# A change to a kernel

A Trainium2 kernel in raw Bass for eight cores. Each change is traced through the code before it is run; then its result is given, and at the end why.

## The inputs

From the reference program:

~~~python
kernel_name = 'mk_macaron_d1_jaxref_1024_dc22c5'
~~~

The reference program's inputs, by name, type and shape, before any split over the cores:

~~~text
L0_attn_x: float32 [2, 8192, 1024]
L0_attn_w_disp: float32 [1024, 256]
L0_attn_b_disp: float32 [256]
L0_attn_w_val: float32 [1024, 1024]
L0_attn_b_val: float32 [1024]
L0_attn_rel_pos_emb: float32 [32, 16]
L0_attn_w_state: float32 [16, 16]
L0_attn_b_state: float32 [16]
L0_attn_w_strain: float32 [16, 16]
L0_attn_b_strain: float32 [16]
L0_attn_w_state_i: float32 [16, 16]
L0_attn_w_state_j: float32 [16, 16]
L0_attn_w_pos: float32 [16, 16]
L0_attn_w_bond_out: float32 [16, 1]
L0_attn_b_bond_out: float32 [1]
L0_attn_w_damage: float32 [16, 16]
L0_attn_b_damage: float32 [16]
L0_attn_w_damage_out: float32 [16, 1]
L0_attn_b_damage_out: float32 [1]
L0_attn_w_cproj: float32 [1024, 1024]
L0_attn_b_cproj: float32 [1024]
L0_ffn_W1: float32 [1024, 4096]
L0_ffn_b1: float32 [4096]
L0_ffn_quantum_phases: float32 [4096]
L0_ffn_quantum_weights_real: float32 [4096]
L0_ffn_quantum_weights_imag: float32 [4096]
L0_ffn_W2: float32 [4096, 1024]
L0_ffn_b2: float32 [1024]
~~~

## The kernel

This version passes the check below. Parts that the changes do not touch are left out, as marked.

~~~python
import math
import numpy as np
import concourse.bass as bass
import concourse.mybir as mybir
from concourse.bass import AP
from concourse.bass_utils import run_bass_kernel_spmd
F32 = mybir.dt.float32
F32R = mybir.dt.float32r
AF = mybir.ActivationFunctionType
AL = mybir.AluOpType
AX = mybir.AxisListType
B, T, C = 2, 8192, 1024
NH, BD, HS, DELTA = 16, 16, 64, 32
# ... lines 14 to 16 left out
NCHUNK, CH = 4, 512
NJT, JT = 4, 128
HB, HALO = 64, 62
XS = HB + CH
QS = XS // 2
TCOL = HALO + CH
KC = C // 128
NU = 32
SLOT = 7 * 512
SROW = NH * 128
# ... lines 27 to 40 left out
class Marks:
# ... lines 42 to 47 left out
    def up(self, name, point=0, by=1):
        self.now[name] = self.now.get(name, 0) + by
        self.table[name, point] = self.now[name]
        return self.sem(name), by
    def dma(self, name, point=0):
        return self.up(name, point, 16)
    def at(self, name, point=0):
        return self.sem(name), self.table[name, point] if self.known else 1
# ... lines 56 to 64 left out
def program(nc, M):
    up, dma, at = M.up, M.dma, M.at
# ... lines 67 to 79 left out
    scratch = nc.dram_tensor("scratch", [NJT * 128 * SROW], F32, kind="Internal")
# ... lines 81 to 85 left out
    wr = SA("wr", 3 * SLOT)
# ... lines 87 to 100 left out
    ones_r = nc.alloc_sbuf_tensor("ones_r", [128, 128], F32R).ap()
    ones_f = SA("ones_f", 128)
    e_rep = SA("e_rep", 32)
    trig, tr_k = SA("trig", 96), SA("tr_k", 96)
    tr_s, tr_c, th = (trig[:, i * 32:(i + 1) * 32] for i in range(3))
    tr_m = tr_k[:, 0:32]
    warm = SA("warm", 2)
    rcol = SA("rcol", 5)
    lnt = SA("lnt", 3 * QS)
    sums = SA("sums", 64)
    ARENA = 32256
    arena = SA("arena", ARENA)
    arena_r = nc.alloc_sbuf_tensor_at(
        "arena_r", [128, ARENA], F32R,
        offset=nc.lookup_mloc(sb["arena"]).addr)
    arena_r, sb["arena_r"] = arena_r.ap(), arena_r
    O_Q, O_LNB, O_H, O_SIN = 0, 4 * 4 * QS, 8064, 10368
    O_MEAN, O_RSTD = 13824, 13824 + XS
    O_S1, O_S5, O_U2, O_U3 = (14976 + i * QS for i in range(4))
    O_ACTS = (16128, 24192)
    O_PRE_B, O_PRE_D, O_ACT_B, O_ACT_D = 0, 2048, 4096, 6144
    O_DISP, O_SQ, O_INVC = 0, 2 * TCOL, 4 * TCOL
    O_WTM, O_WSH = (0, 2048), (4096, 6144)
# ... lines 124 to 129 stand in the diff
    def ar_r(off, n):
        return arena_r[:, off:off + n]
    def grid(name, width, off, *dims):
        return AP(sb[name], off, [[width, 128]] + [list(d) for d in dims])
    def agrid(off, *dims):
        return grid("arena", ARENA, off, *dims)
    def agrid_r(off, *dims):
        return grid("arena_r", ARENA, off, *dims)
    ps = [nc.alloc_psum_tensor("ps%d" % i, [128, 512], F32).ap() for i in range(8)]
    def half_of(key):
        return QS if key[0] in ("a", "ln1", "ln2") and key[1] == 0 else CH // 2
    def x_off(key, kk):
        return kk * XS + (0 if half_of(key) == QS else HB)
    def x_of(key, kk):
        o = x_off(key, kk)
        return x_b[:, o:o + 2 * half_of(key)]
    def x_main(kk):
        return x_b[:, kk * XS + HB:(kk + 1) * XS]
    def xn_of(key, kk):
        o = O_XN + x_off(key, kk)
        return ar(o, 2 * half_of(key))
    def xn_main(kk):
        return ar(O_XN + kk * XS + HB, CH)
    def lnb(kk, which, n):
# ... lines 154 to 159 stand in the diff
        if p[0] == "a":
            return 4 * ((g + 1) % 2)
        return 4 * (((g + 1) if g >= 28 and p[1] < NCHUNK - 1 else g) % 2)
    def before(p, g):
        return (p, g - 1) if g > 0 else (("b", p[1] - 1), NU - 1) if p[0] == "a" and p[1] else None
    def hidden(p, g):
        f, b, r = UNITS[g]
        return O_H + (r % 2) * 2 * XS
    def rhs(p, g, typ, kt):
        nh = half_of(p)
        f, b, r = UNITS[g]
        base = O_Q if f == "f1" else O_ACTS[b % 2]
        return ar(base + typ * 4 * QS + kt * nh, nh)
    def f1_index(b, r):
        return UNITS.index(("f1", b, r))
    def sh3(off, at0, n, shift=0):
        return agrid(off + at0 + shift, (TCOL, 2), (1, n))
    def halves(off):
        return agrid(off, (CH, 2), (1, CH))
    def val(j, lo, n):
        return ar(O_VAL + j * C + lo, n)
    def vals(j, lo, n):
        return ar(O_VALS + j * C + lo, n)
    def wblock(off, n):
        return wr[:, off:off + n]
    QPR = ((BD_STATE, O_QB), (BD_STRAIN, O_PB), (BD_DAMAGE, O_RB))
    W_DISP = 3584
    W_VAL = [5632 + 512 * i for i in range(10)] + [512 * i for i in range(6)]
    W_CP = [3584, 4608, 2048, 5632, 6656, 7680, 8704, 9728]
    ORDER = (0, 2, 1, 3)
    VT = [(n, j) for n in range(2) for j in range(NJT)]
    VBANK = (0, 1, 3, 1, 0, 2, 3, 6)
    def val_steps(d):
        d0, first, count = (0, 16, 16) if d < 16 else (16, 32, 8)
        lo = min(count, -(-count * (d - d0) // 15))
        hi = min(count, -(-count * (d - d0 + 1) // 15))
        return [((first + k) // 8, (first + k) % 8) for k in range(lo, hi)]
    VAL_END = [max([d for d in range(DELTA) if (t, KC - 1) in val_steps(d)], default=-1)
               for t in range(8)]
    def in_place(key):
        return key[0] == "ln1" and key[1] > 0
    QC = CH // 2
    def folded(key):
# ... lines 203 to 208 stand in the diff
    def tensor_program(pe):
        def stats(key, base):
            nh = half_of(key)
            for kk in ((0, 6, 7) if folded(key) else range(KC)):
                if kk == 0 and folded(key):
                    pe.wait_ge(*at("sum_x", key))
                else:
                    pe.wait_ge(*at("cast_a" if cast_on_act(key, kk) else "cast_d", (key, kk)))
                for half in range(2):
                    pe.matmul(ps[base + half][:, 0:nh], ones_r,
                              lnb(kk, 0, 2 * nh)[:, half * nh:(half + 1) * nh],
                              start=(kk == 0), stop=(kk == KC - 1))
                if kk == 0 and folded(key):
                    pe.wait_ge(*at("sum_q", key))
                else:
                    pe.wait_ge(*at("square", (key, kk)))
                for half in range(2):
                    mm = pe.matmul(ps[base + 2 + half][:, 0:nh], ones_r,
                                   lnb(kk, 1, 2 * nh)[:, half * nh:(half + 1) * nh],
# ... lines 228 to 244 stand in the diff
            f, b, r = UNITS[g]
            nh, w0, s = half_of(p), slot_of(p, g) * SLOT, set_of(p, g)
            first = f == "f1" and b == 0 and r == 0
            def product(a, typ, bank, opens, signal):
                for kt in range(4):
                    mm = pe.matmul(ps[bank][:, 0:nh], wr[:, w0 + a * 512 + kt * 128:
                                                         w0 + a * 512 + (kt + 1) * 128],
                                   rhs(p, g, typ, kt), start=(opens and kt == 0),
                                   stop=(kt == 3), skip_group_check=not opens)
                mm.then_inc(*up(signal, (p, g)))
            def activations(typ):
                if first:
                    ln = ("ln1" if p[0] == "a" else "ln3", p[1])
                    pe.wait_ge(*at("xn", (ln, typ)))
            if part in ("all", "p1"):
                pe.wait_ge(*at("w%d" % slot_of(p, g), (p, g)))
                if f == "f2":
                    pe.wait_ge(*at("act_t", (p, f1_index(b, 3))))
                if p[0] == "a" and p[1] == 0 and g < 2:
                    if g == 1:
                        pe.wait_ge(*at("var", (("ln1", 0), 1)))
                elif p[0] == "a" and g < 2:
                    pe.wait_ge(*at("dve_out", (("b", p[1] - 1), 30 + g)))
                elif p[0] == "b" and g == 0:
                    pe.wait_ge(*at("x_att", (p[1], 1, KC - 2)))
                elif p[0] == "b" and g == 1:
                    pe.wait_ge(*at("var", (("ln3", p[1]), 0)))
# ... lines 272 to 283 left out
            if part in ("all", "rest"):
                if p[0] == "b" and g < 2:
                    pe.wait_ge(*(at("x_att", (p[1], 1, KC - 1)) if g == 0 else
                                 at("var", (("ln3", p[1]), 1))))
# ... lines 288 to 307 left out
        def val_mm(c, t, kk):
# ... lines 309 to 324 left out
            mm = pe.matmul(bank, xn_main(kk)[:, j * 128:(j + 1) * 128],
                           wblock(W_VAL[n * 8 + kk], 512), start=(kk == 0), stop=(kk == KC - 1))
            if kk == KC - 1:
                mm.then_inc(*up("val_mm", (c, t)))
        def estimates(c, j):
            if j >= 2:
                pe.wait_ge(*at("shifted", (c, j - 2)))
            else:
                pe.wait_ge(*at("logit", (c, 3)))
            for i in range(4):
                mm = pe.matmul(ps[j % 2][:, i * 128:(i + 1) * 128],
                               ar(O_EST[i] + j * 128, 128),
                               perm_s[:, (i // 2) * 128:(i // 2 + 1) * 128], start=True, stop=True)
            mm.then_inc(*up("est_mm", (c, j)))
        def turn(c, j, q):
            pe.wait_ge(*at("rd%d%d" % (j % 2, q), (c, j)))
            if (j, q) >= (0, 2):
                jj, qq = (j, q - 2) if q >= 2 else (j - 1, q + 2)
                pe.wait_ge(*at("wbl", (c, jj, qq)))
            for i in range(4):
                tr = pe.transpose(ps[2 + q % 2][:, i * 128:(i + 1) * 128],
                                  ar(O_WSH[j % 2] + (4 * q + i) * 128, 128), iden_s)
            tr.then_inc(*up("sh_t", (c, j, q)))
        def banded(c, j, q):
            bank = ps[4 + (j % 2) * 2 + q // 2]
            pe.wait_ge(*at("wbl", (c, j, q)))
            if q == 0:
                pe.wait_ge(*at("vs%d" % j, c))
            if q % 2 == 0 and j >= 2:
                pe.wait_ge(*at("att", (c, j - 2, q // 2)))
            for i in range(0, 4, 2):
                for b, src in ((0, vals), (1, val)):
                    for odd in range(2):
                        h = 4 * q + i + odd
                        col = ((h // 2) % 4) * 128 + b * 64
                        mm = pe.matmul(bank[odd * 64:(odd + 1) * 64, col:col + 64],
                                       src(j, h * 64, 64),
                                       ar(O_WBL[q % 2] + (i + odd) * 128 + b * 64, 64),
                                       start=True, stop=True)
            mm.then_inc(*up("band_mm", (c, j, q)))
# ... lines 365 to 368 left out
        for c in range(NCHUNK):
# ... lines 370 to 375 left out
            def disp(mi, kk):
                pe.wait_ge(*at("xn2", (c, kk)))
                mm = pe.matmul(ps[mi], wblock(W_DISP + kk * 256 + mi * 128, 128), xn_main(kk),
                               start=(kk == 0), stop=(kk == KC - 1))
                if kk == KC - 1:
                    mm.then_inc(*up("disp_mm", (c, mi)))
            def qpr(i, mi):
                pe.wait_ge(*at("disp_done", (c, mi)))
                pe.matmul(ps[2 + 2 * i + mi], QPR[i][0], ar(O_DISP + mi * TCOL + HALO, CH),
# ... lines 385 to 396 left out
            if c == 0:
                for mi in range(2):
                    for kk in range(KC):
                        mm = pe.matmul(ps[2 + mi][:, 0:HALO],
# ... lines 401 to 403 left out
                    mm.then_inc(*up("disp_mm", ("h", mi)))
                for i, (w, dst) in enumerate(QPR):
# ... lines 406 to 416 left out
            row = O_RSTD + 2 * half_of(key) - CH
            for j in range(NJT):
                mm = pe.matmul(ps[1][:, j:j + 1], arena[0:1, row + j * 128:row + (j + 1) * 128],
                               warm[0:1, 0:1], start=True, stop=True)
            if c == 0:
                mm = pe.matmul(ps[1][0:HB, 4:5], arena[0:1, O_RSTD:O_RSTD + HB], warm[0:1, 0:1],
                               start=True, stop=True)
            mm.then_inc(*up("rcol_mm", c))
# ... lines 425 to 427 left out
            for mi in range(2):
                pe.wait_ge(*at("state", (c, mi)))
                pe.matmul(ps[2 + mi], BD_SI, ar(O_ST + mi * TCOL + HALO, CH), start=True,
                          stop=True).then_inc(*up("si_mm", (c, mi)))
            for mi in range(2):
                pe.matmul(ps[4 + mi], BD_SJ, ar(O_ST + mi * TCOL + HALO, CH), start=True,
# ... lines 434 to 441 left out
            for d in range(DELTA):
# ... lines 443 to 450 left out
                for half in range(2):
                    i = half * 2 + hi
                    gb, gd = grp ^ (2 * half), grp ^ 1 ^ (2 * half)
                    pe.matmul(ps[i][32 * gb:32 * gb + 32, 0:CH], mast_b[:, 3 - dd:35 - dd],
                              act_b[:, half, :], start=(dd == 0), stop=(dd == 3))
                    mm = pe.matmul(ps[4 + i][32 * gd:32 * gd + 32, 0:CH],
                                   mast_d[:, 3 - dd:35 - dd], act_d[:, half, :],
                                   start=(dd == 0), stop=(dd == 3))
                mm.then_inc(*up("logit_mm", (c, d)))
                for t, kk in val_steps(d):
                    val_mm(c, t, kk)
            for kk in range(KC):
                val_mm(c, 5, kk)
            pe.wait_ge(*at("val_out", (c, 4)))
            estimates(c, 0)
            estimates(c, 1)
            for kk in range(KC):
                val_mm(c, 6, kk)
                if kk == 3:
                    estimates(c, 2)
            estimates(c, 3)
            for kk in range(KC):
                val_mm(c, 7, kk)
            if c == 0:
                for n in range(2):
                    for kk in range(KC):
                        mm = pe.matmul(ps[4 + n][0:HB, 0:512], ar(O_XN + kk * XS, HB),
                                       wblock(W_VAL[n * 8 + kk], 512), start=(kk == 0),
                                       stop=(kk == KC - 1))
# ... lines 480 to 493 stand in the diff
                        pe.wait_ge(*at("x_att", (c, half, mo - 2) if mo >= 2 else (c, 0, mo + 6)))
                    for kk in range(KC):
                        mm = pe.matmul(ps[mo % 2][:, 0:QC], wblock(W_CP[mo] + kk * 128, 128),
                                       ar(O_ATT + kk * CH + half * QC, QC), start=(kk == 0),
                                       stop=(kk == KC - 1))
# ... lines 499 to 504 stand in the diff
            unit(("b", c), 0, "p2")
            unit(("b", c), 0, "rest")
            unit(("b", c), 1, "rest")
            p = ("b", c)
            for g in range(2, NU):
                if g == 28 and c < NCHUNK - 1:
                    pe.wait_ge(*at("dve_out", (p, 26)))
                    pe.wait_ge(*at("snap5", (p, 26)))
                    stats(("ln1", c + 1), 0)
                unit(p, g)
    def vector_program(v):
        def done(op):
            op.then_inc(*up("dve_step", "s"))
            v.wait_ge(*M.last("dve_step"))
        def combine_weights(p, g):
            w0 = slot_of(p, g) * SLOT
            def blk(i):
                return wr[:, w0 + i * 512:w0 + (i + 1) * 512]
            v.wait_ge(*at("w%d" % slot_of(p, g), (p, g)))
            done(v.tensor_add(blk(S1), blk(S3), blk(A22)))
            v.tensor_sub(blk(S3), blk(A11), blk(S3))
            done(v.tensor_sub(blk(S2), blk(S1), blk(A11)))
            v.tensor_sub(blk(S4), blk(A12), blk(S2)).then_inc(*up("s_done", (p, g)))
        def average(key, half, base):
            nh = half_of(key)
            v.wait_ge(*at("sums", (key, half if key[0] == "ln3" else KC - 1)))
            done(v.tensor_copy(ar(O_MEAN + half * nh, nh), ps[base + half][:, 0:nh]))
        def variance(key, half, base):
            nh = half_of(key)
            mean, ta = ar(O_MEAN + half * nh, nh), lnt[:, half * QS:half * QS + nh]
            done(v.tensor_mul(ta, mean, mean))
            v.scalar_tensor_tensor(ta, ps[base + 2 + half][:, 0:nh], EPS, ta, AL.add,
                                   AL.subtract).then_inc(*up("var", (key, half)))
        def moments(key, half, base):
            average(key, half, base)
            variance(key, half, base)
        def root(key, half):
            nh = half_of(key)
# ... lines 543 to 548 left out
        def quarter(key, typ, row):
            nh = half_of(key)
            return (agrid(O_Q + typ * 4 * QS, (nh, 4), (1, nh)),
                    agrid(row + (typ % 2) * nh, (0, 4), (1, nh)))
        def centre(key, typ):
            nh = half_of(key)
# ... lines 555 to 562 left out
        def combine_xn(key, typ):
            nh = half_of(key)
# ... lines 565 to 576 left out
        def ln_piece(key, i, base):
            if i == 0:
                moments(key, 0, base)
                if in_place(key):
                    moments(key, 1, base)
# ... lines 582 to 584 left out
                if not in_place(key):
                    moments(key, 1, base)
# ... lines 587 to 600 left out
        def cast(key, kk):
            n = 2 * half_of(key)
            v.tensor_copy(lnb(kk, 0, n), x_of(key, kk)).then_inc(*up("cast_d", (key, kk)))
        def fold_x(key, kk):
            nh = half_of(key)
# ... lines 606 to 610 left out
            total = lnf(0, 0, n)
# ... lines 612 to 617 left out
            if last:
                v.tensor_copy(lnb(0, 0, n), lnf(0, 0, n)).then_inc(*up("sum_x", key))
        def fold_q(key, kk):
            n, last = 2 * half_of(key), kk == 5
            for k in ((0, 1) if kk == 1 else (kk,)):
                v.wait_ge(*at("square", (key, k)))
            done(v.tensor_add(lnf(0, 1, n), lnf(0, 1, n), lnf(kk, 1, n)))
            if last:
                v.tensor_copy(lnb(0, 1, n), lnf(0, 1, n)).then_inc(*up("sum_q", key))
# ... lines 627 to 636 left out
        def hidden_tail(p, g):
            f, b, r = UNITS[g]
            n, h = 2 * half_of(p), hidden(p, g)
# ... lines 640 to 645 left out
        def combine_acts(p, g):
            f, b, r = UNITS[g]
            nh = half_of(p)
# ... lines 649 to 655 left out
        def unit(p, g):
            f, b, r = UNITS[g]
            nh, s = half_of(p), set_of(p, g)
# ... lines 659 to 712 left out
        v.tensor_copy(ones_r, ones_f).then_inc(*up("dve_setup"))
        key = ("ln1", 0)
        for kk in range(KC):
# ... lines 716 to 724 left out
        for c in range(NCHUNK):
# ... lines 726 to 728 left out
            nh = half_of(key)
# ... lines 730 to 749 left out
            row = O_RSTD + 2 * nh - CH
            def displaced(point, mi, n, bank, factor, at0):
                dst = ar(O_DISP + mi * TCOL + at0, n)
                v.wait_ge(*at("disp_mm", (point, mi)))
                done(v.tensor_mul(dst, bank, ar(factor, n)))
                v.tensor_scalar_add(dst, dst, bdisps[:, mi:mi + 1]).then_inc(
                    *up("disp_done", (point, mi)))
            for mi in range(2):
                displaced(c, mi, CH, ps[mi], row, HALO)
# ... lines 759 to 765 left out
            else:
                for i, (w, dst) in enumerate(QPR):
                    op = v.tensor_copy(sh3(dst, 0, HALO), carry[:, i * 2 * HALO:(i + 1) * 2 * HALO]
# ... lines 769 to 771 left out
            for mi in range(2):
                m0 = mi * TCOL
                v.wait_ge(*at("qpr", (c, 0, mi)))
                for i, sft in enumerate((1, 2, 4, 8, 16)):
# ... lines 776 to 791 left out
            for mi in range(2):
                v.wait_ge(*at("si_mm", (c, mi)))
                v.tensor_sub(ar(O_BV + mi * CH, CH), ps[2 + mi],
                             ar(O_PB + mi * TCOL + HALO, CH)).then_inc(*up("bv", (c, mi)))
            for mi in range(2):
                v.wait_ge(*at("sj_mm", (c, mi)))
                pcol = ar(O_PB + mi * TCOL + HALO, CH)
# ... lines 799 to 816 left out
            for i, (w, dst) in enumerate(QPR):
                op = v.tensor_copy(carry[:, i * 2 * HALO:(i + 1) * 2 * HALO]
                                   .rearrange("p (m t) -> p m t", m=2), sh3(dst, CH, HALO))
            op.then_inc(*up("carried", c))
            v.wait_ge(*at("gelu_d", (c, DELTA - 1)))
            for wi in range(2):
                v.memset(ar(O_WTM[wi], SROW), 0.0).then_inc(*up("wtm_zero", (c, wi)))
            for i in ORDER:
                est = ar(O_EST[i], CH)
                v.wait_ge(*at("sig", (c, i)))
                op = v.scalar_tensor_tensor(est, ar(O_SIG + i * CH, CH), -10.0, est, AL.mult, AL.add)
# ... lines 828 to 831 left out
            def shift(j):
# ... lines 833 to 835 left out
                if j >= 2:
                    v.wait_ge(*at("shifted", (c, j - 2)))
# ... lines 838 to 849 left out
                op.then_inc(*up("shifted", (c, j)))
            def weights(j):
# ... lines 852 to 858 left out
                if j > 0:
                    v.wait_ge(*at("w_norm", (c, j - 1)))
                done(v.reciprocal(sums[:, 48:64], sums[:, 32:48]))
                if j >= 2:
                    v.wait_ge(*at("wr%d" % (j - 2), c))
                else:
                    v.wait_ge(*at("wtm_zero", (c, j)))
                for half in range(2):
                    rec = sums[:, 48 + half * 8:56 + half * 8][:, None, :, None].broadcast_to(
                        [128, 2, 8, 16])
                    op = v.tensor_mul(
                        agrid(O_WTM[j % 2] + half * 1024 + 33, (16, 2), (128, 8), (1, 16)),
                        agrid(ex + half * 256, (128, 2), (16, 8), (1, 16)), rec)
                op.then_inc(*up("w_norm", (c, j)))
            def attended(j):
                for half in range(2):
                    v.wait_ge(*at("band_mm", (c, j, 2 * half + 1)))
                    v.tensor_add(
                        agrid(O_ATT + half * 4 * CH + j * 128, (CH, 4), (1, 128)),
                        ps[4 + (j % 2) * 2 + half].rearrange("p (k t) -> p k t", k=4),
                        bvalc[:, half * 4:(half + 1) * 4][:, :, None].broadcast_to([128, 4, 128])
                    ).then_inc(*up("att", (c, j, half)))
            v.wait_ge(*at("logit", (c, 3)))
            shift(0)
            for j in range(NJT):
# ... lines 884 to 918 stand in the diff
            centre(key, B11)
            residual(1, 2)
            root(key, 0)
            scale(key, B11)
            residual(1, 3)
            centre(key, B21)
            residual(1, 4)
            scale(key, B21)
            residual(1, 5)
            combine_weights(("b", c), 0)
            residual(1, 6)
            residual(1, 7)
            moments(key, 1, 4)
            centre(key, B12)
            root(key, 1)
            scale(key, B12)
            combine_xn(key, T1)
            centre(key, B22)
# ... lines 937 to 942 stand in the diff
        def square(key, kk, src):
            n = 2 * half_of(key)
            dst = lnf(kk, 1, n) if folded(key) and kk < 6 else lnb(kk, 1, n)
            if in_place(key):
                dst = dst.rearrange("p (a b) -> p a b", a=2)
            a.activation(dst, src, AF.Square).then_inc(*up("square", (key, kk)))
        def roots(key, halves_of=(0, 1)):
            nh = half_of(key)
            if 0 in halves_of:
                a.activation(warm[:, 1:2], warm[:, 0:1], AF.Ln)
            for half in halves_of:
                r = ar(O_RSTD + half * nh, nh)
                a.wait_ge(*at("var", (key, half)))
                a.activation(r, lnt[:, half * QS:half * QS + nh], AF.Ln).then_inc(
                    *up("ln", (key, half)))
                a.wait_ge(*at("ln", (key, half)))
                a.activation(r, r, AF.Exp, scale=-0.5).then_inc(*up("root", (key, half)))
        def q_tile(key, kk):
            nh = half_of(key)
            return agrid(O_Q + (kk // 4) * 8 * QS + (kk % 4) * nh, (4 * QS, 2), (1, nh))
        def ln_in(key, kk):
            if key[0] == "ln1":
                nh = half_of(key)
                a.wait_ge(*at("xq%d" % (kk // 4), key[1]))
                if kk > 5:
                    a.copy(agrid_r(O_LNB + kk * 2 * XS, (nh, 2), (1, nh)),
                           q_tile(key, kk)).then_inc(*up("cast_a", (key, kk)))
                square(key, kk, q_tile(key, kk))
            else:
                a.wait_ge(*at("dve_out", (("a", key[1]), 28 + kk // 2)))
                if cast_on_act(key, kk):
                    a.copy(lnb(kk, 0, 2 * half_of(key)), x_of(key, kk)).then_inc(
                        *up("cast_a", (key, kk)))
                square(key, kk, x_of(key, kk))
        def unit(p, g):
            f, b, r = UNITS[g]
            nh, s, prev = half_of(p), set_of(p, g), before(p, g)
            tail = prev is not None and UNITS[prev[1]][0] == "f1"
            if tail:
                pf, pb, pr = UNITS[prev[1]]
                h, n = hidden(*prev), 2 * half_of(prev[0])
# ... lines 984 to 993 left out
            a.copy(ar(O_S1, nh), ps[s][:, 0:nh]).then_inc(*up("snap1", (p, g)))
            if tail:
                ph = half_of(prev[0])
# ... lines 997 to 1005 left out
            a.copy(ar(O_S5, nh), ps[s + 2][:, 0:nh]).then_inc(*up("snap5", (p, g)))
            if f == "f1":
                a.wait_ge(*at("p2", (p, g)))
                a.copy(ar(hidden(p, g), nh), ps[s][:, 0:nh]).then_inc(*up("c11", (p, g)))
        for kk in range(1, KC, 2):
            load_x0(a, kk)
        a.wait_ge(*at("dve_setup"))
        for kk in range(KC):
            a.wait_ge(*at("x0_%d" % kk))
            square(("ln1", 0), kk, x_of(("ln1", 0), kk))
        a.wait_ge(*at("trig_arg"))
        a.activation(trig[:, 0:64], trig[:, 0:64], AF.Sin).then_inc(*up("trig"))
        roots(("ln1", 0))
        a.wait_ge(*at("trig_done"))
        for c in range(NCHUNK):
# ... lines 1021 to 1028 left out
            roots(key)
            if c == 0:
                for i, (w, dst) in enumerate(QPR):
                    for mi in range(2):
                        a.wait_ge(*at("qpr_mm", ("h", i, mi)))
                        a.copy(ar(dst + mi * TCOL, HALO), ps[(4, 6, 2)[i] + mi][:, 0:HALO]
                               ).then_inc(*up("qpr", ("h", i, mi)))
            for i, (w, dst) in enumerate(QPR):
                for mi in range(2):
                    a.wait_ge(*at("qpr_mm", (c, i, mi)))
                    a.copy(ar(dst + mi * TCOL + HALO, CH), ps[2 + 2 * i + mi]).then_inc(
# ... lines 1040 to 1045 left out
            def bond_out(i):
                a.wait_ge(*at("logit_mm", (c, 15 if i % 2 == 0 else 31)))
                a.activation(ar(O_EST[i], CH), ps[i], AF.Identity,
# ... lines 1049 to 1057 left out
            if c == 0:
                a.copy(rcol[0:HB, 4:5], ps[1][0:HB, 4:5])
            a.copy(rcol[:, 0:4], ps[1][:, 0:4]).then_inc(*up("rcol", c))
# ... lines 1061 to 1074 left out
                    val_out(1)
                for t in range(2, 5):
                    if VAL_END[t] == d - 1:
                        val_out(t)
                if d == 16:
                    bond_out(0)
                    bond_out(2)
            def exponentials(j):
                ex = ar(O_EX[j % 2], 512)
                a.wait_ge(*at("shifted", (c, j)))
                a.activation(ex, ex, AF.Exp).then_inc(*up("exp", (c, j)))
            bond_out(1)
            bond_out(3)
            a.wait_ge(*at("carried", c))
            for i in ORDER:
                a.activation(ar(O_SIG + i * CH, CH), ps[4 + i], AF.Sigmoid,
                             bias=bdmgor).then_inc(*up("sig", (c, i)))
            if VAL_END[4] == DELTA - 1:
                val_out(4)
            val_out(5)
            exponentials(0)
            exponentials(1)
# ... lines 1097 to 1126 stand in the diff
                if 24 <= g < 28 and c < NCHUNK - 1:
                    for kk in (2 * (g - 24), 2 * (g - 24) + 1):
                        ln_in(("ln1", c + 1), kk)
                if g == 28 and c < NCHUNK - 1:
                    roots(("ln1", c + 1))
    def sync_program(sp):
        def load_unit(p, g):
            f, b, r = UNITS[g]
            if p[0] == "b" and g < 3:
                sp.wait_ge(*(at("val_mm", (p[1], 7)) if g == 0 else
                             at("cp_mm", (p[1], 1, (1, 6)[g - 1]))))
            elif g >= 3:
                sp.wait_ge(*at("p4", (p, g - 3)))
            elif p[1] > 0:
                sp.wait_ge(*at("p4", (("b", p[1] - 1), 29 + g)))
            s = slot_of(p, g)
            sp.dma_start(wblock(s * SLOT, 2048), (w1u if f == "f1" else w2u)[4 * b + r]).then_inc(
                *dma("w%d" % s, (p, g)))
        def load_wval(c, i):
            n, kk = i // 8, i % 8
            sp.dma_start(wblock(W_VAL[i], 512),
                         wval[kk * 128:(kk + 1) * 128, n * 512:(n + 1) * 512]).then_inc(
                *dma("wv%d" % i, c))
        def load_wcp(c, mo):
            sp.dma_start(wblock(W_CP[mo], 1024), wcpre[mo]).then_inc(*dma("wcp%d" % mo, c))
        for kk in range(0, KC, 2):
            load_x0(sp, kk)
            if kk == 2:
                sp.dma_start(cpack_s, din["cpack"].ap()).then_inc(*dma("consts"))
        for g in range(3):
            load_unit(("a", 0), g)
        for c in range(NCHUNK):
            p = ("a", c)
            for g in range(3 if c == 0 else 0, NU):
                load_unit(p, g)
            sp.wait_ge(*at("p4", (p, 29)))
            sp.dma_start(wblock(W_DISP, 2048), wdispT.ap()).then_inc(*dma("wdisp", c))
            for i in range(16):
                if i == 3:
                    sp.wait_ge(*at("p4", (p, 30)))
                elif i == 10:
                    sp.wait_ge(*at("p4", (p, 31)))
                load_wval(c, i)
            sp.wait_ge(*at("disp_mm", (c, 1)))
            if c == 0:
                sp.wait_ge(*at("disp_mm", ("h", 1)))
            load_wcp(c, 0)
            load_wcp(c, 1)
            if c > 0:
# ... lines 1176 to 1185 stand in the diff
                    if j >= 2:
                        sp.wait_ge(*at("sh_t", (c, j - 2, q)))
                    for b in range(2):
                        sp.dma_start(ar(O_WSH[j % 2] + q * 512, 512)[b * 64:(b + 1) * 64],
# ... lines 1190 to 1208 stand in the diff
        def done(op):
            op.then_inc(*up("pool_step", "s"))
            g.wait_ge(*M.last("pool_step"))
        def load_q(c):
            nh, t0 = CH // 2, 128 + c * CH
            for typ in (B11, B12, B21, B22):
                g.dma_start(agrid(O_Q + typ * 4 * QS, (nh, 4), (1, nh)),
                            AP(xT, (typ // 2) * 512 * (128 + TC) + t0 + (typ % 2) * nh,
                               [[128 + TC, 128], [128 * (128 + TC), 4], [1, nh]])).then_inc(
                    *dma("xq%d" % (typ // 2), c))
        g.wait_ge(*at("consts"))
        done(g.tensor_copy(tr_s, tr_th))
        done(g.tensor_scalar_add(tr_c, tr_th, HPI))
        done(g.tensor_scalar_mul(th, b1h, 0.1))
        done(g.tensor_add(th, th, tr_th))
        done(g.tensor_scalar(tr_k, trig, 1.0 / TWOPI, ROUND, AL.mult, AL.add))
        done(g.tensor_scalar(tr_k, tr_k, -ROUND, -TWOPI, AL.add, AL.mult))
        done(g.tensor_add(trig, trig, tr_k))
        g.tensor_scalar(trig, trig, PI, -PI, AL.min, AL.max).then_inc(*up("trig_arg"))
        g.wait_ge(*at("trig_arg"))
        g.wait_ge(*at("trig"))
        done(g.tensor_mul(tr_c, tr_c, kq))
# ... lines 1231 to 1242 left out
        for c in range(NCHUNK):
            g.wait_ge(*at("p4", (("a", c), NU - 1)))
            g.dma_start(ar(O_INVC, TCOL - 31), din["invc"][c]).then_inc(*dma("invc", c))
            if c > 0:
                g.wait_ge(*at("xn2", (c, KC - 1)))
                g.wait_ge(*at("vc", c - 1))
                g.dma_start(vals(0, 0, C)[0:64], vcarry).then_inc(*dma("vs0", c))
            for t in range(8):
                n, j = VT[t]
                g.wait_ge(*at("val_out", (c, t)))
                g.dma_start(vals(j, n * 512, 512)[64:128], val(j, n * 512, 512)[0:64]).then_inc(
                    *dma("vs%d" % j, c))
                if j < NJT - 1:
                    g.dma_start(vals(j + 1, n * 512, 512)[0:64],
                                val(j, n * 512, 512)[64:128]).then_inc(*dma("vs%d" % (j + 1), c))
                else:
                    if c > 0:
                        g.wait_ge(*at("vs0", c))
                    g.dma_start(vcarry[:, n * 512:(n + 1) * 512],
                                val(j, n * 512, 512)[64:128]).then_inc(*dma("vc", c))
# ... lines 1263 to 1265 left out
            for i in range(4):
                g.wait_ge(*at("dve_out", (("b", c), 28 + i)))
                for kk in (2 * i, 2 * i + 1):
                    g.dma_start(out_d[kk * 128:(kk + 1) * 128, c * CH:(c + 1) * CH],
                                x_main(kk)).then_inc(*dma("out%d" % kk, c))
            for kk in range(KC):
                g.wait_ge(*at("out%d" % kk, c))
                if c < NCHUNK - 1:
                    g.dma_start(x_main(kk), xT[kk * 128:(kk + 1) * 128,
                                               128 + (c + 1) * CH:128 + (c + 2) * CH]).then_inc(
                        *dma("xb%d" % kk, c + 1))
# ... lines 1277 to 1290 left out
def kernel(**inputs):
# ... lines 1292 to 1298 left out
    def units(w, halves):
        u = np.empty((16, 128, 4, 4, 128), np.float32)
        for i in range(16):
            (ca, cb), (ra, rb) = halves(i)
            for q, (col, rows) in enumerate(((ca, ra), (ca, rb), (cb, rb), (cb, ra))):
# ... lines 1304 to 1322 left out
    for half in range(2):
# ... lines 1324 to 1326 left out
    for kk in range(KC):
# ... lines 1328 to 1368 left out
    for core in range(NCORE):
# ... lines 1370 to 1381 left out
        if kchunk == 0:
# ... lines 1383 to 1388 left out
            tok = np.arange(-31, CH)
# ... lines 1390 to 1392 left out
        m["cpack"] = pack.copy()
# ... lines 1394 to 1400 left out
    for core in range(NCORE):
# ... lines 1402 to 1404 left out
~~~

## The check

Each version is built for the chip and then run in the instruction-level simulator with its race detector on. The run must end, and the outputs must be finite and agree with the reference within bounds. A version can fail by a data race, a semaphore race, a deadlock, NaN or inf, wrong values, a read of memory that it has not written, or a refusal by the build. The simulator fills memory that was never written with NaN and refuses most reads of bytes that still belong to an earlier tile.

## Change 1, to the kernel above

~~~diff
--- before.py
+++ after.py
@@ -124,6 +124,7 @@
     O_VAL, O_VALS, O_XN, O_SIG = 8192, 12288, 16384, 25088
     O_ATT, O_QB, O_PB, O_RB = 20992, 25088, 26236, 27384
     O_ST, O_EX, O_BV, O_WBL = 28532, (27136, 27648), 29680, (30704, 31216)
+    O_LN3 = (16384, 25088)
     O_EST = (28532, 31728, 29044, 29680)
     def ar(off, n):
         return arena[:, off:off + n]
@@ -154,6 +155,11 @@
         return ar_r(O_LNB + kk * 2 * XS + which * XS, n)
     def lnf(kk, which, n):
         return ar(O_LNB + kk * 2 * XS + which * XS, n)
+    L3 = ["x", "q"] + [(kk, 1) for kk in range(1, 6)] + [(6, 0), (7, 0), (6, 1), (7, 1)]
+    def ln3(half, what):
+        return ar(O_LN3[half] + L3.index(what) * (CH // 2), CH // 2)
+    def ln3_r(half, what):
+        return ar_r(O_LN3[half] + L3.index(what) * (CH // 2), CH // 2)
     def slot_of(p, g):
         return (g + (NU if p[0] == "a" else 0)) % 3
     def set_of(p, g):
@@ -203,6 +209,10 @@
         return key[0] == "ln3" or in_place(key)
     def cast_on_act(key, kk):
         return in_place(key) or (key[0] == "ln2" and kk < 6)
+    def scr_out(eng, c, j):
+        eng.wait_ge(*at("w_norm", (c, j)))
+        eng.dma_start(AP(scratch, j * 128 * SROW, [[SROW, 128], [1, SROW]]),
+                      ar(O_WTM[j % 2], SROW)).then_inc(*dma("wr%d" % j, c))
     def load_x0(eng, kk):
         eng.dma_start(x_of(("a", 0), kk), xT[kk * 128:(kk + 1) * 128, 128 - HB:128 + CH]).then_inc(
             *dma("x0_%d" % kk))
@@ -228,17 +238,15 @@
                                    start=(kk == 0), stop=(kk == KC - 1))
                 mm.then_inc(*up("sums", (key, kk)))
         def stats_half(key, half, base):
-            nh = half_of(key)
             for kk in (0, 6, 7):
                 pe.wait_ge(*(at("sum_x", (key, half)) if kk == 0 else
                              at("cast_d", (key, half, kk))))
-                pe.matmul(ps[base + half][:, 0:nh], ones_r,
-                          lnb(kk, 0, 2 * nh)[:, half * nh:(half + 1) * nh],
+                pe.matmul(ps[base + half][:, 0:QC], ones_r, ln3_r(half, (kk, 0) if kk else "x"),
                           start=(kk == 0), stop=(kk == KC - 1))
                 pe.wait_ge(*(at("sum_q", (key, half)) if kk == 0 else
                              at("square", (key, half, kk))))
-                mm = pe.matmul(ps[base + 2 + half][:, 0:nh], ones_r,
-                               lnb(kk, 1, 2 * nh)[:, half * nh:(half + 1) * nh],
+                mm = pe.matmul(ps[base + 2 + half][:, 0:QC], ones_r,
+                               ln3_r(half, (kk, 1) if kk else "q"),
                                start=(kk == 0), stop=(kk == KC - 1))
             mm.then_inc(*up("sums", (key, half)))
         def unit(p, g, part="all"):
@@ -480,14 +488,7 @@
                     mm.then_inc(*up("valh_mm", n))
                 pe.wait_ge(*at("valh_out", 1))
             pe.wait_ge(*at("val_out", (c, 7)))
-            steps = [(j, q) for j in range(NJT) for q in range(4)]
-            for i, (j, q) in enumerate(steps):
-                turn(c, j, q)
-                if i > 0:
-                    banded(c, *steps[i - 1])
-            banded(c, NJT - 1, 3)
-            pe.wait_ge(*at("att", (c, NJT - 1, 1)))
-            for half in range(2):
+            def project(half):
                 for mo in range(KC):
                     pe.wait_ge(*at("wcp%d" % mo, c))
                     if half or mo >= 2:
@@ -499,6 +500,18 @@
                     mm.then_inc(*up("cp_mm", (c, half, mo)))
                     if half and mo == 0:
                         stats_half(("ln3", c), 0, 4)
+            steps = [(j, q) for j in range(NJT) for q in range(4)]
+            for i, (j, q) in enumerate(steps):
+                turn(c, j, q)
+                if i > 0:
+                    banded(c, *steps[i - 1])
+                if i == 8:
+                    pe.wait_ge(*at("shifted", (c, NJT - 1)))
+                    pe.wait_ge(*at("att", (c, 1, 1)))
+                    project(0)
+            banded(c, NJT - 1, 3)
+            pe.wait_ge(*at("att", (c, NJT - 1, 1)))
+            project(1)
             stats_half(("ln3", c), 1, 4)
             unit(("b", c), 0, "p1")
             unit(("b", c), 1, "p1")
@@ -884,35 +897,36 @@
                 if j + 1 < NJT:
                     shift(j + 1)
                 weights(j)
-            for j in range(NJT):
-                attended(j)
+            attended(0)
+            attended(1)
             key = ("ln3", c)
-            v.wait_ge(*at("vc", c))
             def residual(half, mo):
                 n0, n1 = half * QC, (half + 1) * QC
                 xm = x_main(mo)[:, n0:n1]
-                sx, sq = lnf(0, 0, CH)[:, n0:n1], lnf(0, 1, CH)[:, n0:n1]
+                sx, sq = ln3(half, "x"), ln3(half, "q")
                 v.wait_ge(*at("cp_mm", (c, half, mo)))
                 v.scalar_tensor_tensor(xm, ps[mo % 2][:, 0:QC], bcpcol[:, mo:mo + 1], xm, AL.add,
                                        AL.add).then_inc(*up("x_att", (c, half, mo)))
                 v.wait_ge(*at("x_att", (c, half, mo)))
                 if mo > 5:
-                    v.tensor_copy(lnb(mo, 0, CH)[:, n0:n1], xm).then_inc(
+                    v.tensor_copy(ln3_r(half, (mo, 0)), xm).then_inc(
                         *up("cast_d", (key, half, mo)))
                 elif mo > 0:
                     done(v.tensor_add(sx, x_main(0)[:, n0:n1] if mo == 1 else sx, xm))
                     if mo == 5:
-                        v.tensor_copy(lnb(0, 0, CH)[:, n0:n1], sx).then_inc(
+                        v.tensor_copy(ln3_r(half, "x"), sx).then_inc(
                             *up("sum_x", (key, half)))
                 if 1 < mo < 7:
                     for k in ((0, 1) if mo == 2 else (mo - 1,)):
                         v.wait_ge(*at("square", (key, half, k)))
-                    done(v.tensor_add(sq, sq, lnf(mo - 1, 1, CH)[:, n0:n1]))
+                    done(v.tensor_add(sq, sq, ln3(half, (mo - 1, 1))))
                     if mo == 6:
-                        v.tensor_copy(lnb(0, 1, CH)[:, n0:n1], sq).then_inc(
+                        v.tensor_copy(ln3_r(half, "q"), sq).then_inc(
                             *up("sum_q", (key, half)))
             for mo in range(KC):
                 residual(0, mo)
+            attended(2)
+            attended(3)
             residual(1, 0)
             residual(1, 1)
             moments(key, 0, 4)
@@ -937,6 +951,7 @@
             scale(key, B22)
             for typ in (T2, T3, T4):
                 combine_xn(key, typ)
+            v.wait_ge(*at("vc", c))
             for g in range(NU):
                 unit(("b", c), g)
     def scalar_program(a):
@@ -1097,30 +1112,40 @@
             exponentials(2)
             val_out(6)
             exponentials(3)
+            scr_out(a, c, 2)
+            scr_out(a, c, 3)
             val_out(7)
             if c == 0:
                 for n in range(2):
                     a.wait_ge(*at("valh_mm", n))
                     a.activation(vals(0, n * 512, 512)[0:HB], ps[4 + n][0:HB, :], AF.Copy,
                                  scale=rcol[0:HB, 4:5]).then_inc(*up("valh_out", n))
-            for j in range(NJT):
+            def turned(j, q):
+                a.wait_ge(*at("sh_t", (c, j, q)))
+                if (j, q) >= (0, 2):
+                    jj, qq = (j, q - 2) if q >= 2 else (j - 1, q + 2)
+                    a.wait_ge(*at("band_mm", (c, jj, qq)))
+                a.copy(ar(O_WBL[q % 2], 512), ps[2 + q % 2]).then_inc(*up("wbl", (c, j, q)))
+            key = ("ln3", c)
+            def squares(half, mo):
+                dst = (ln3_r if mo > 5 else ln3)(half, (mo, 1) if mo else "q")
+                a.wait_ge(*at("x_att", (c, half, mo)))
+                a.activation(dst, x_main(mo)[:, half * QC:(half + 1) * QC], AF.Square
+                             ).then_inc(*up("square", (key, half, mo)))
+            for j in range(2):
                 for q in range(4):
-                    a.wait_ge(*at("sh_t", (c, j, q)))
-                    if (j, q) >= (0, 2):
-                        jj, qq = (j, q - 2) if q >= 2 else (j - 1, q + 2)
-                        a.wait_ge(*at("band_mm", (c, jj, qq)))
-                    a.copy(ar(O_WBL[q % 2], 512), ps[2 + q % 2]).then_inc(*up("wbl", (c, j, q)))
-            key = ("ln3", c)
+                    turned(j, q)
+            turned(2, 0)
+            for mo in range(KC):
+                squares(0, mo)
+            for j, q in [(2, 1), (2, 2), (2, 3)] + [(3, q) for q in range(4)]:
+                turned(j, q)
+            for mo in range(KC):
+                squares(1, mo)
+                if mo == 2:
+                    roots(key, (0,))
+            roots(key, (1,))
             a.wait_ge(*at("vc", c))
-            for half in range(2):
-                for mo in range(KC):
-                    dst = (lnf if mo < 6 else lnb)(mo, 1, CH)[:, half * QC:(half + 1) * QC]
-                    a.wait_ge(*at("x_att", (c, half, mo)))
-                    a.activation(dst, x_main(mo)[:, half * QC:(half + 1) * QC], AF.Square
-                                 ).then_inc(*up("square", (key, half, mo)))
-                    if half and mo == 2:
-                        roots(key, (0,))
-            roots(key, (1,))
             p = ("b", c)
             for g in range(NU):
                 unit(p, g)
@@ -1176,10 +1201,6 @@
                 sp.wait_ge(*at("val_mm", (c, 3)))
                 for mo in (3, 4, 5, 6):
                     load_wcp(c, mo)
-            def scr_out(j):
-                sp.wait_ge(*at("w_norm", (c, j)))
-                sp.dma_start(AP(scratch, j * 128 * SROW, [[SROW, 128], [1, SROW]]),
-                             ar(O_WTM[j % 2], SROW)).then_inc(*dma("wr%d" % j, c))
             def scr_in(j):
                 sp.wait_ge(*at("wr%d" % j, c))
                 for q in range(4):
@@ -1190,19 +1211,17 @@
                                      AP(scratch, (2 * j + b) * 64 * SROW + q * 512,
                                         [[SROW - 1, 64], [1, 512]])).then_inc(
                             *dma("rd%d%d" % (j % 2, q), (c, j)))
-            scr_out(0)
-            scr_out(1)
+            scr_out(sp, c, 0)
+            scr_out(sp, c, 1)
             scr_in(0)
             scr_in(1)
-            scr_out(2)
-            scr_out(3)
-            scr_in(2)
-            scr_in(3)
             sp.wait_ge(*at("val_mm", (c, 7)))
             if c == 0:
                 sp.wait_ge(*at("valh_mm", 1))
             for mo in ((2, 3, 4, 5, 6, 7) if c == 0 else (2, 7)):
                 load_wcp(c, mo)
+            scr_in(2)
+            scr_in(3)
             for g in range(NU):
                 load_unit(("b", c), g)
     def gpsimd_program(g):
~~~

### Trace

1. The hunks in order.
   - New `O_LN3 = (16384, 25088)`, `L3`, `ln3` and `ln3_r`: a compact ln3 buffer for each half.
   - `scr_out` moves to program scope and takes an engine.
   - `stats_half` reads `ln3_r`.
   - PE: `project(half)`; `project(0)` runs inside the step loop at `i == 8`, behind waits on `shifted` and `att`, and `project(1)` runs after it.
   - DVE: attended 0,1, then residual(0,·), then attended 2,3. The `vc` wait moves down to just before the units.
   - ACT: issues scr_out 2,3; `turned` and `squares` interleave; the `vc` wait moves later.
   - SP: the wcp loads now precede scr_in 2,3.

2. Extents. `L3` has 2+5+4 = 11 entries of 256 words, so 2816.
   - Half 0 covers 16384..19200. This lies inside O_XN (16384 + 8·576 = 20992) and below O_ATT at 20992.
   - Half 1 covers 25088..27904. It overlaps SIG/QB (25088..27136), PB, RB, EX[0] (27136..27648) and half of EX[1], and stops short of O_EST at 28532.
   - Are xn readers finished when half 0 is first written? The first writer is ACT `squares(0, 0)` behind `x_att`, which follows `cp_mm`, a PE matmul queued after val_mm 7 and the `c == 0` valh matmuls. The Trainium skill's TensorE page has matmuls start and complete in program order, so the readers are done.
   - Half 1 is written after residual(1,0), behind every `weights(j)` on DVE, so EX and SIG are dead.

3. Is each ln3 element written before it is read?
   - "q": ACT at mo 0, since `(mo, 1) if mo else "q"`. (1,1)..(5,1) come from ACT at mo 1..5; (6,1) and (7,1) go through `ln3_r`.
   - "x": DVE at mo 1, from x_main(0) + xm. It accumulates through mo 5, then is copied in place through `ln3_r`.
   - DVE at mo 2 waits for squares 0 and 1, then adds (1,1). At mo 6 it waits for square 5, adds (5,1) and rounds "q".
   - (6,0) and (7,0) are the DVE casts. `stats_half` waits for sum_x, cast_d, sum_q and square for each of kk 0, 6, 7. All names and indices exist in `L3`.

4. PE at i = 8: turn(2,0), banded(1,3), the waits, project(0).
   - Banks 0 and 1 last held the estimates, read by DVE `shift`. `shifted (c,3)` covers that.
   - project(0) reads O_ATT columns kk·512 + 0..255, so j 0 and 1. attended writes half 0 then half 1 of each j, so `att (c,1,1)` is the fourth increment and covers all four.
   - attended(2) and (3) write columns 256..511, which are disjoint.
   - Bank reuse inside: mo ≥ 2 waits for x_att (0, mo-2); project(1) mo 0,1 waits for x_att (0, mo+6).

5. Can PE, DVE and ACT lock here?
   - DVE attended(1) needs band_mm (1,3), issued just before PE's wait.
   - banded(1,3) needs wbl (1,3). ACT turned(1,3) needs sh_t (1,3) and band_mm (1,1), both earlier on PE.
   - turned(2,0) needs band_mm (1,2), issued at i = 7. ACT then enters squares(0,·), fed by DVE residual(0,·), which is fed by project(0).
   - DVE residual(0,6) needs square 5, which needs only x_att 5. After mo 7 PE issues turn(2,1), and ACT is at turned(2,1).
   - turn(2,1) needs wbl (1,3), already done. banded(2,0) needs att (0,0), also done.
   - banded(3,·) needs att (1,·). DVE attended(2) waits for band_mm (2,1) and (2,3). No cycle appears.

6. ACT's scr_out 2 and 3 precede val_out(7). Could w_norm (c,3) depend on val_out(7)?
   - weights(3) needs wr1, which SP's scr_out(1) issues after w_norm 1 without any of the changed waits. Its exponentials(3) is already issued.
   - shift(3) needs est_mm 3, which PE issues before val_mm 7 and behind shifted (1). The opening lines of weights are left out, but the printed ones name nothing from val_out.
   - PE's `val_out (c,7)` wait stands after these. There is no loop.

7. SP order: scr_out 0,1; scr_in 0,1; wait for val_mm 7 (and valh_mm at c = 0); wcp loads; scr_in 2,3.
   - val_mm 7 does not need rd of j = 2 or 3. scr_in(2) waits for wr2 from ACT and sh_t (0,q).
   - PE's turn(2,0) is reached through steps 0..7, which use only rd of j 0 and 1. project(0)'s wcp loads are issued before scr_in(2), so no wait there is starved.
   - W_CP[2] = 2048..3072 replaces W_VAL words behind val_mm 7, as the wait requires.

8. DMA hazards of scr_out on ACT. Plain DMAs are legal from ACT under the Trainium skill's DMA page, which also warns that queue order does not order DMAs.
   - scr_in(2) waits for the full wr2 before reading, and the DMA waits for w_norm before reading WTM[0].
   - WTM[0] is rewritten by weights(2) only after wr0. Later writers of 0..4096 (`centre` into O_Q) follow wr → rd → transpose → band_mm → att → cp_mm. wr2 and wr3 are incremented on one queue only.

9. The moved `vc` waits: vcarry DMAs read val(3) at 11264..12288. Which new early writes can reach that?
   - The old LNB span 4608..13824 did; the ln3 buffers do not.
   - MEAN 13824..14400 and RSTD 14400..14976 lie in VALS, whose PE readers precede project(1) and whose DMAs are waited for through `vs`.
   - `centre`, `scale` and `combine_xn` write O_Q slots of 1152 words. A suspicion: eight typ slots would reach 9216, into val(0). SLOT holds seven products and O_H = 8064 = 7·1152, so seven slots end below 8192; val(0) would in any case be guarded by the PE's waits on vs. Hidden buffers at 8064 and up are written only in the units, after `vc` on both DVE and ACT.

10. Remaining banks.
    - stats_half half 0 uses 4 and 6 inside project(1), behind att (c,3,1), so all attended reads are over. Half 1 uses 5 and 7.
    - turned copies read 2 and 3 while project uses 0 and 1.
    - Slot weights: w0's DMA covers 0..2048, clear of W_CP[2]. `combine_weights` on slot 0 runs after residual(1,5), so cp_mm (1,2) is past. Slot 1 waits for cp_mm (1,1), slot 2 for (1,6).

11. Weighing: no unordered pair, cycle or unwritten read appears. The riskiest new access is ACT and DVE writing ln3 half 0 over xn while the attention steps still run. It is closed by `v.wait_ge(*at("cp_mm", (c, half, mo)))`, behind PE's in-order val matmuls. The forecast is a pass, with residual doubt in the unprinted lines.

Verdict before the run: it passes the check (chance of passing: 88 in 100).

### Result

The version passed the check.

## Why change 1 passed

A near version failed with a data race:

~~~text
RaceCondition: Single-core race (core 0)
WRITE(arena) without proper synchronization with prior op WRITE(arena) that updates s_rd02 to 48, but this WRITE only waited on s_rd02 >= 32. The prior op is SDMA packets on HWDGE queue of SP (qSPDynamicHW) engines 0,1,2,3,4,5,6,7,8,9,10,11,12,13,14,15 (#84 on engine 0).
Prior Instruction I-26910 :  SP DMACopy out=[dt.float32@arena_set+5120:[[32256, 64], [1, 512]]] in=[dt.float32@scratch_set+525312:[[2047, 64], [1, 512]]] queue=qSPDynamicHW mode=Copy oob_is_err=True cce_op=AluOpType.bypass single_packet=False ant_dge_precooked=False  update:S[s_rd02]+=16
[cut]
~~~

From that version to this one (the hunks that bear on the fault; 3 others are left out):

~~~diff
--- before.py
+++ after.py
@@ -125,4 +125,5 @@
     O_ATT, O_QB, O_PB, O_RB = 20992, 25088, 26236, 27384
     O_ST, O_EX, O_BV, O_WBL = 28532, (27136, 27648), 29680, (30704, 31216)
+    O_LN3 = (16384, 25088)
     O_EST = (28532, 31728, 29044, 29680)
     def ar(off, n):
@@ -155,4 +156,9 @@
     def lnf(kk, which, n):
         return ar(O_LNB + kk * 2 * XS + which * XS, n)
+    L3 = ["x", "q"] + [(kk, 1) for kk in range(1, 6)] + [(6, 0), (7, 0), (6, 1), (7, 1)]
+    def ln3(half, what):
+        return ar(O_LN3[half] + L3.index(what) * (CH // 2), CH // 2)
+    def ln3_r(half, what):
+        return ar_r(O_LN3[half] + L3.index(what) * (CH // 2), CH // 2)
     def slot_of(p, g):
         return (g + (NU if p[0] == "a" else 0)) % 3
@@ -900,5 +904,5 @@
                 n0, n1 = half * QC, (half + 1) * QC
                 xm = x_main(mo)[:, n0:n1]
-                sx, sq = lnf(0, 0, CH)[:, n0:n1], lnf(0, 1, CH)[:, n0:n1]
+                sx, sq = ln3(half, "x"), ln3(half, "q")
                 v.wait_ge(*at("cp_mm", (c, half, mo)))
                 v.scalar_tensor_tensor(xm, ps[mo % 2][:, 0:QC], bcpcol[:, mo:mo + 1], xm, AL.add,
@@ -906,17 +910,17 @@
                 v.wait_ge(*at("x_att", (c, half, mo)))
                 if mo > 5:
-                    v.tensor_copy(lnb(mo, 0, CH)[:, n0:n1], xm).then_inc(
+                    v.tensor_copy(ln3_r(half, (mo, 0)), xm).then_inc(
                         *up("cast_d", (key, half, mo)))
                 elif mo > 0:
                     done(v.tensor_add(sx, x_main(0)[:, n0:n1] if mo == 1 else sx, xm))
                     if mo == 5:
-                        v.tensor_copy(lnb(0, 0, CH)[:, n0:n1], sx).then_inc(
+                        v.tensor_copy(ln3_r(half, "x"), sx).then_inc(
                             *up("sum_x", (key, half)))
                 if 1 < mo < 7:
                     for k in ((0, 1) if mo == 2 else (mo - 1,)):
                         v.wait_ge(*at("square", (key, half, k)))
-                    done(v.tensor_add(sq, sq, lnf(mo - 1, 1, CH)[:, n0:n1]))
+                    done(v.tensor_add(sq, sq, ln3(half, (mo - 1, 1))))
                     if mo == 6:
-                        v.tensor_copy(lnb(0, 1, CH)[:, n0:n1], sq).then_inc(
+                        v.tensor_copy(ln3_r(half, "q"), sq).then_inc(
                             *up("sum_q", (key, half)))
             for mo in range(KC):
@@ -1124,5 +1129,5 @@
             key = ("ln3", c)
             def squares(half, mo):
-                dst = (lnf if mo < 6 else lnb)(mo, 1, CH)[:, half * QC:(half + 1) * QC]
+                dst = (ln3_r if mo > 5 else ln3)(half, (mo, 1) if mo else "q")
                 a.wait_ge(*at("x_att", (c, half, mo)))
                 a.activation(dst, x_main(mo)[:, half * QC:(half + 1) * QC], AF.Square
~~~

The easiest place to break was where half 0's statistics go, because change 1 runs them while the attention loop is still turning tiles. The near version kept them at `lnf`, which starts at `O_LNB` = 4·4·288 = 4608, inside `O_WSH[0]` (4096..6144).

The message's prior write starts at arena 5120 = 4096 + 2·512 and reads scratch at 525312 = 4·131072 + 1024. That is `scr_in(2)`, q = 2, b = 0, which takes `s_rd02` to 48. The later write is cut from the message. Of the half 0 writes that these hunks move, only those at `lnf(0, 1)`, 5184..5440, meet the DMA's 5120..5632, and `squares(0, 0)` is the first of them. ACT had then passed only `turned(2, 0)`, whose turn waits for `rd00` of tile 2. For `rd02` the known count was tile 0's 32.

`O_LN3 = (16384, 25088)` puts half 0 at 16384..19200, over xn. Its last PE readers precede `project(0)`, and `squares` waits for `x_att`, behind `cp_mm`. In the kernel before the change, the same `lnf` addresses were safe because every `attended(j)` preceded `residual(0, mo)`, so all turns were over. The deciding rule comes from the message: a write must be ordered after an earlier write to the same bytes.

The trace in hindsight. The forecast was right. Step 2 decided it: 11·256 = 2816 words, so half 0 ends at 19200 inside the xn range, and its xn readers end before `cp_mm`. Step 5 rightly puts `squares(0,·)` straight after `turned(2,0)`. Step 9 names the old span 4608..13824 but weighs it only against val(3); the `O_WSH` tiles at 4096..8192, where the near version failed, are never set against it. Its limit of seven O_Q slots is inferred from `SLOT` and `O_H`, as the typ names are left out. Step 6 rests partly on the left-out opening of `weights`. The pass settles both doubts for the simulator; a chip was not run.

To carry over. When a stage is moved forward into a loop, set each address it writes against the buffers that the loop's later trips still load, and check which trip's DMA count the writer has actually reached.
